# A change to a kernel

A Trainium2 kernel in raw Bass. Each change is traced through the code before it is run; then its result is given, and at the end why.

## The inputs

The reference program's inputs, by name, type and shape:

~~~text
x: float32 [3125, 128]
src: int32 [53125]
dst: int32 [53125]
edge_attr_4: float32 [53125, 4]
edge_type_64: int32 [53125]
L0_gnn_W_w: float32 [128, 128]
L0_gnn_W_b: float32 [128]
L0_gnn_a_w: float32 [4, 64]
L0_gnn_a_b: float32 [4]
L1_gnn_W: float32 [128, 128]
L2_gnn_agg_W: float32 [128, 128]
L2_gnn_agg_b: float32 [128]
L2_gnn_edge_W1: float32 [4, 128]
L2_gnn_edge_b1: float32 [128]
L2_gnn_edge_W2: float32 [128, 1]
L2_gnn_edge_b2: float32 [1]
L2_gnn_upd_W1: float32 [256, 128]
L2_gnn_upd_b1: float32 [128]
L2_gnn_upd_W2: float32 [128, 128]
L2_gnn_upd_b2: float32 [128]
L2_gnn_ln_g: float32 [128]
L2_gnn_ln_b: float32 [128]
L2_gnn_res_W: float32 [128, 128]
L3_gnn_W_self: float32 [128, 128]
L3_gnn_b_self: float32 [128]
L3_gnn_W_msg: float32 [128, 128]
L3_gnn_b_msg: float32 [128]
L3_gnn_rel_emb: float32 [64, 128]
~~~

## The kernel

This version passes the check below. Parts that the changes do not touch are left out, as marked.

~~~python
import concourse.bass as bass
from concourse import mybir
from contextlib import ExitStack
fp32 = mybir.dt.float32
bf16 = mybir.dt.bfloat16
fp32r = mybir.dt.float32r
i32 = mybir.dt.int32
ALU = mybir.AluOpType
ACT = mybir.ActivationFunctionType
AX = mybir.AxisListType.X
P = 128
F = 128
H = 4
FH = F // H
U = 4
ROW0 = F + H
KW = F + 2 * H
KB = 3
VW = ROW0 + 1
GW = 160
BT = 6
# ... lines 22 to 39 left out
def gnn_kernel(nc, ins, out):
    N = ins["x"].shape[0]
    E = ins["src"].shape[0]
    NB = -(-N // P)
    LASTR = N - (NB - 1) * P
    NN = NB * P
# ... lines 46 to 51 left out
    JN = NB + 1
    NT = NB * JN
# ... lines 54 to 56 left out
    NBATCH = -(-NT // BT)
    BANKS = -(-NB // 4)
    BP = 4 * BANKS
    KGROUPS = -(-NB // KB)
# ... lines 61 to 67 left out
    REST = SETS - SB
# ... lines 69 to 71 left out
    HBANK = (BANKS + 1) // 2
    HNB = 4 * HBANK
    QBANK = HBANK // 2
    QNB = 4 * QBANK
    PIECES = [(0, QNB), (QNB, HNB), (HNB, NB)]
    ACT1 = range(0, HNB - 4)
    ACT2 = range(NB - (NB - HNB) // 2, NB)
    assert QNB and QNB <= ACT1[-1] and HNB < ACT2[0]
    def blocks(i):
        return range(4 * i, min(4 * i + 4, NB))
    def nodes(i):
        return slice(blocks(i)[0], blocks(i)[-1] + 1)
    def piece_of(i):
        return 0 if i < QBANK else 1 if i < HBANK else 2
# ... lines 86 to 102 left out
    def batch(k):
        return range(BT * k, min(BT * k + BT, NT))
# ... lines 105 to 118 left out
    with ctx:
        def sb(name, shape, dt=fp32):
            return ctx.enter_context(nc.sbuf_tensor(name, shape, dt))
        def sem(name):
            return ctx.enter_context(nc.semaphore(name))
# ... lines 124 to 137 left out
        X = sb("X", [P, NB, F])
        XT = sb("XT", [P, NN])
# ... lines 140 to 146 left out
        SUMS = big[:, AG_0:AG_0 + NB * VW].rearrange("p (b k) -> p b k", k=VW)
        SPLIT = big[:, AG_0:AG_0 + NB * ROW0]
        NX = big[:, NX_0:NX_0 + NN].rearrange("p (b f) -> p b f", f=F)
# ... lines 150 to 161 left out
        XH = xh_r[:, 0:NN].rearrange("p (b f) -> p b f", f=F)
        XL = xl_r[:, 0:NN].rearrange("p (b f) -> p b f", f=F)
# ... lines 164 to 185 left out
        CT = NREL * 4
        ohs = ring[:, 0:3 * (2 * OH1 + CT)].rearrange("p (r n) -> p r n", r=3)
        ohx = ring[:, 3840:3840 + 2 * (2 * OH1 + CT)].rearrange("p (r n) -> p r n", r=2)
        adj = ring[:, 6400:6400 + ABUF * 4 * P].rearrange("p (r n) -> p r n", r=ABUF)
        adjf = adjf_r[:, :].rearrange("p (r n) -> p r n", r=XBUF)
        identr = identr_r[:, :]
# ... lines 192 to 197 left out
        ohd = vo[:, 3 * BT * VW:3 * BT * (VW + P)].rearrange("p (r t k) -> p r t k", r=3, t=BT)
        adj3v = vo[:, 0:3 * ACH * 2 * P].bitcast(bf16).rearrange("p (r k n) -> p r k n", r=3, k=ACH)
        PAY = vo[:, 0:PAYS * JN * CW].bitcast(bf16).rearrange("p (r c k j) -> p r c k j", r=2, k=PAYS, j=JN)
        g_row = vo[:, 0:ROW0]
# ... lines 202 to 210 left out
        g_w = vo[:, 1230:1230 + H]
        g_idx = vo[:, 1242:1243].bitcast(i32)
        g_dix = vo[:, 1244:1245].bitcast(i32)
# ... lines 214 to 219 stand in the diff
        EWS = sb("EWS", [P, NT])
        SD = sb("SD", [P, 2, NCH])
        SI = vo[:, 0:2 * NCH].bitcast(i32).rearrange("p (k c) -> p k c", k=2)
# ... lines 223 to 232 left out
        iotam = sb("iotam", [P, P])
        iotab = sb("iotab", [P, P], bf16)
        pcol = sb("pcol", [P, 1])
        pcolm = sb("pcolm", [P, 1])
        ident = sb("ident", [P, P])
# ... lines 238 to 286 left out
        S = sb("S", [4, U, P])
# ... lines 288 to 301 left out
        wself = sb("wself", [P, NB, H])
# ... lines 303 to 317 left out
        rden = sb("rden", [P, NB, H])
        st = sb("st", [P, NB, 6])
        ma = sb("ma", [P, NB])
        mb = sb("mb", [P, NB])
        mean2 = sb("mean2", [P, NB])
        eps = sb("eps", [P, 1])
        rstd = sb("rstd", [P, NB])
        shift = sb("shift", [P, NB])
# ... lines 326 to 374 left out
        place_done = sem("place_done")
        slots_cp = sem("slots_cp")
# ... lines 377 to 386 left out
        sdp_ready = sem("sdp_ready")
        gen_ready = sem("gen_ready")
# ... lines 389 to 394 stand in the diff
        hots_src = sem("hots_src")
        hots_dst = sem("hots_dst")
        gathered_up = sem("gathered_up")
        scattered = sem("scattered")
        z_step = sem("z_step")
        z_ready = sem("z_ready")
# ... lines 401 to 408 stand in the diff
        rc_out = sem("rc_out")
        norm_act = sem("norm_act")
        norm_dve = sem("norm_dve")
        var_ready = sem("var_ready")
        std_ready = sem("std_ready")
        scale_ready = sem("scale_ready")
        xt_act = sem("xt_act")
        xt_dve = sem("xt_dve")
        xp_top = sem("xp_top")
        xp_rest = sem("xp_rest")
        xp_mid = sem("xp_mid")
        xp_low = sem("xp_low")
        pairs_ready = sem("pairs_ready")
# ... lines 422 to 426 left out
        identr_ready = sem("identr_ready")
# ... lines 428 to 441 left out
        upx = sem("upx")
# ... lines 443 to 461 left out
        g_self = sem("g_self")
# ... lines 463 to 475 left out
        def norm_wait(eng, n, piece=2):
            eng.wait_ge(norm_act, 3 * n - 2 + piece)
            if piece:
                eng.wait_ge(norm_dve, 2 * n - 2 + piece)
# ... lines 480 to 488 left out
        def batch_end(k):
            return min(BT * (k + 1), NT)
# ... lines 491 to 509 left out
        def _(sp):
# ... lines 511 to 618 left out
            for piece, (b0_, b1_) in enumerate(PIECES):
                norm_wait(sp, 5, piece)
                b1_ = min(b1_, NB - 1)
# ... lines 622 to 625 left out
        def _(pool):
            G = nc.gpsimd
            G.iota(iota_i[:, :], pattern=[[1, P]], base=0, channel_multiplier=0).then_inc(iotas, 1)
            G.iota(m16_i[:, :], pattern=[[0, P // 16], [1, 16]], base=0, channel_multiplier=0).then_inc(iotas, 1)
            G.iota(pcol_i[:, :], pattern=[[0, 1]], base=0, channel_multiplier=1).then_inc(iotas, 1)
            G.iota(thr_i[:, :], pattern=[[P, NB]], base=0, channel_multiplier=0).then_inc(iotas, 1)
            pool.wait_ge(consts, 1)
            G.memset(attr[MAIN:P, :], 0.0).then_inc(pool_consts, 1)
            pool.wait_ge(pool_consts, 1)
            G.memset(zeros[:, :], 0.0).then_inc(pool_consts, 1)
            G.memset(onesb[:, :], 1.0).then_inc(pool_consts, 1)
            G.memset(SLc[:, :, :, :], 0.0).then_inc(pool_consts, 1)
            G.memset(attrS[:, :, ATT:ATW], 1.0).then_inc(pool_consts, 1)
            pool.wait_ge(iotas, 4)
            G.tensor_copy(IJ[:, :], iota_i[:, 1:JN + 1]).then_inc(pool_consts, 1)
            G.tensor_copy(IB, iota_i[:, 1:NB + 1].unsqueeze(2).to_broadcast([P, NB, CW])).then_inc(pool_consts, 1)
            pool.wait_ge(base_ready, 1)
            pool.wait_ge(fields_ready, 1)
            for b in range(NB):
                at = pool.value_load(cbi[0:1, b:b + 1], min_val=0, max_val=NCH - CW)
                G.tensor_copy(Wk[:, b, :, :], comb[:, 0:2, bass.ds(at, CW)])
                G.tensor_copy(Wp[:, b, 0, :, :, :], comb[:, 2:5, bass.ds(at, CW)].rearrange("p k c -> p c k").unsqueeze(3).to_broadcast([P, CW, 3, 2])).then_inc(win_cp, 1)
            pool.wait_ge(attr_tr, 4)
            G.tensor_copy(IN, iota_i[:, :].unsqueeze(2).to_broadcast([P, P, CW])).then_inc(pool_consts, 1)
            for h in range(2):
                cs = slice(16 * HALF[h][0], 16 * (HALF[h][-1] + 1))
                pool.wait_ge(ew_act, 3 * h + 2)
                G.tensor_tensor(ewr[:, cs], EW[:, cs], ewp[:, 0, cs], ALU.subtract).then_inc(ew_sub, 1)
                pool.wait_ge(ew_act, 3 * h + 3)
                pool.wait_ge(ew_sub, 2 * h + 1)
                G.tensor_tensor(ewp[:, 2, cs], ewr[:, cs], ewp[:, 1, cs], ALU.subtract).then_inc(ew_sub, 1)
                pool.wait_ge(ew_sub, 2 * h + 2)
                for b in (range(0, EARLY), range(EARLY, NB))[h]:
                    at = pool.value_load(cbi[0:1, b:b + 1], min_val=0, max_val=NCH - CW)
                    G.tensor_copy(Wp[:, b, 1, :, :, :], ewp[:, :, bass.ds(at, CW)].rearrange("p k c -> p c k").unsqueeze(3).to_broadcast([P, CW, 3, 2])).then_inc(win_ew, 1)
            pool.wait_ge(place_done, NB)
            G.memset(vals[:, :, :, ROW0:VW], 1.0).then_inc(ones_col, 1)
            general = general_of(pool)
            def sums_gather(L):
                wide = ROW0 if L == 0 else F
                kind, ago = min(L, 1), max(L - 1, 0) * NCH
                with pool.Fori(0, NCH) as c:
                    pool.wait_ge(g_idxs[kind], c + (ago + 1))
                    pool.sem_inc(passed, 1)
                    G.indirect_dma_start(g_row[:, 0:wide], None, tab[L],
                                         bass.IndirectOffsetOnAxis(ap=g_idx[:, 0:1], axis=0)).then_inc(g_got[kind], 16)
                    if L == 0:
                        G.indirect_dma_start(g_nd, None, ndt,
                                             bass.IndirectOffsetOnAxis(ap=g_dix[:, 0:1], axis=0)).then_inc(g_got[kind], 16)
                    if L == 3:
                        G.indirect_dma_start(g_rel, None, ins["rel_emb"],
                                             bass.IndirectOffsetOnAxis(ap=g_dix[:, 0:1], axis=0)).then_inc(g_got[kind], 16)
            with pool.If(general == 1):
                pool.wait_ge(g_tab, 16)
                with pool.Fori(0, NCH) as c:
                    pool.wait_ge(g_max_i, c + 1)
                    pool.sem_inc(passed, 1)
                    G.indirect_dma_start(g_row, None, tab[0],
# ... lines 684 to 696 stand in the diff
            pool.wait_ge(cnt_ready, 1)
            for i in range(BANKS):
                s = nodes(i)
                n = len(blocks(i))
                pool.wait_ge(gathered_up, NT + NT * (i + 1) // (BANKS + 2))
                G.tensor_tensor(bias3[:, s, :], cnt[:, s].unsqueeze(2).to_broadcast([P, n, F]),
                                bmsg[:, :].unsqueeze(1).to_broadcast([P, n, F]), ALU.mult).then_inc(bias3_step, 1)
                pool.wait_ge(bias3_step, 2 * i + 1)
                G.tensor_tensor(bias3[:, s, :], bias3[:, s, :], bself[:, :].unsqueeze(1).to_broadcast([P, n, F]), ALU.add).then_inc(bias3_step, 1)
# ... lines 706 to 708 left out
            for i in range(BANKS):
                norm_wait(pool, 3, piece_of(i))
                G.tensor_tensor(T1[:, nodes(i), :], T1[:, nodes(i), :],
                                lng[:, :].unsqueeze(1).to_broadcast([P, len(blocks(i)), F]), ALU.mult).then_inc(g_done, 1)
# ... lines 713 to 715 left out
        KEY0 = REST - (-BANKS // 2)
        NSTEP = max(NB + 3, KEY0 + KGROUPS + 2)
        def turn_steps(n):
            return [m for m in (2 * (n - REST), 2 * (n - REST) + 1) if 0 <= m < BANKS]
        def key_steps(n):
            t = n - KEY0
            return [(part, t - part) for part in range(3) if 0 <= t - part < KGROUPS]
        key_at = {}
        for n in range(NSTEP):
# ... lines 725 to 730 stand in the diff
        def pieces_by(b):
            return 2 * SB * (b - 1) // (NB - 2) if b >= 2 else 0
        def row_step(q):
            return min(4 * q + 3, NB - 1) + 2
        def xt_wait(eng, n, i):
            if i < HBANK:
                eng.wait_ge(xt_dve, (n - 1) * HBANK + i + 1)
            else:
                eng.wait_ge(xt_act, (n - 1) * (BANKS - HBANK) + i - HBANK + 1)
        @block.scalar
        def _(act):
# ... lines 742 to 757 left out
            for k in range(2):
                act.wait_ge(edge_tr, k + 1)
                C.copy(SD[:, k, :].rearrange("p (g u) -> p u g", u=U), columns(5 + k)).then_inc(edge_cp, 1)
            act.wait_ge(edge_tr, 3)
            C.copy(TY[:, :].rearrange("p (g u) -> p u g", u=U), columns(7)).then_inc(edge_cp, 1)
            for k in range(4):
                act.wait_ge(attr_tr, 1 + k)
                C.copy(attrE.rearrange("p g (u k) -> p k u g", k=4)[:, k, :, :], columns(k)).then_inc(attr_cols, 1)
            act.wait_ge(attr_cols, 4)
            C.copy(attrS[:, :, 0:16], attrE).then_inc(part_act, 1)
            act.wait_ge(part_dve, 1)
            C.copy(attrS[:, :, 16:32], attrE).then_inc(part_act, 1)
            def heads_copy(k):
                act.wait_ge(w0_tr, k + 1)
                if k == 0:
                    C.copy(W0T[:, :], bank(3)[:, 0:F]).then_inc(w0_cp, 1)
                elif k == 1:
                    C.copy(W0[:, F:KW], bank(3)[:, F:F + 2 * H]).then_inc(w0_cp, 1)
                else:
                    C.copy(WmT[:, :], bank(3)[:, 2 * P:3 * P])
                    C.copy(WsT[:, :], bank(3)[:, 3 * P:4 * P]).then_inc(w0_cp, 1)
            def attr_copy(i):
# ... lines 780 to 782 left out
                C.copy(arT[0:ATK, i % 2, :], bankb(i % 2)[0:ATK, 0:GE]).then_inc(ar_cp, 1)
            def ew_sigmoid(h):
# ... lines 785 to 788 left out
                C.activation(sg, bank(4), ACT.Sigmoid, bias=be2[:, 0:1]).then_inc(sg_ready, 1)
# ... lines 790 to 795 left out
            def ew_parts(h):
                cs = slice(16 * HALF[h][0], 16 * (HALF[h][-1] + 1))
                act.wait_ge(ew_act, 3 * h + 1)
                C.copy(ewp[:, 0, cs], EW[:, cs]).then_inc(ew_act, 1)
                act.wait_ge(ew_sub, 2 * h + 1)
                C.copy(ewp[:, 1, cs], ewr[:, cs]).then_inc(ew_act, 1)
# ... lines 802 to 823 left out
            def slots_copy(b):
                act.wait_ge(place_done, b + 1)
                v = bank(5 + b % 2)[:, 0:3 * JN].rearrange("p (k j) -> p k j", j=JN)
                C.copy(SLr[:, :, b * JN:(b + 1) * JN], v[:, 0:2, :])
                C.copy(SLc[:, :, :, even_spot(b)], v).then_inc(slots_cp, 1)
            def key_part(part, i):
# ... lines 830 to 832 left out
                s = slice(b[0], b[-1] + 1)
                if part == 0:
                    if i == 0:
                        act.wait_ge(ew_mm, SETS)
# ... lines 837 to 842 stand in the diff
                if n < NB:
                    slots_copy(n)
                if n < REST:
                    hidden_piece(2 * (SB + n) + 1)
                for m in turn_steps(n):
                    act.wait_ge(xt_tr, m + 1)
                    C.copy(XT[:, cols(m)], bank(m % 4)[:, 0:width(m)]).then_inc(xt_ready, 1)
# ... lines 850 to 853 left out
                for q in range(BANKS):
                    if n == row_step(q):
                        act.wait_ge(row_tr, q + 1)
                        if q >= 2:
# ... lines 858 to 863 stand in the diff
                each = -(-NB * H // NBATCH)
                for n in range(k * each, min(k * each + each, NB * H)):
                    b, f = n // H, n % H
# ... lines 867 to 873 stand in the diff
                C.copy(SUMS[:, b, :], bank(6 + b % 2)[:, 0:VW]).then_inc(sums_cp, 1)
            for k in range(NBATCH):
                n = len(batch(k))
                act.wait_ge(z_ready, k + 1)
                if k >= 3:
# ... lines 879 to 884 stand in the diff
            for b in range(NB):
                if NBATCH <= ((b + 1) * JN - 1) // BT + 2:
                    sums_copy(b)
            general = general_of(act)
            with act.If(general == 1):
                act.wait_ge(g_nodes, 1)
                C.activation(wself[:, :, :], zz[:, :, :], ACT.Exp).then_inc(g_self, 1)
# ... lines 892 to 907 stand in the diff
                    C.copy(XT[:, cols(i)], PS[:, cols(i)]).then_inc(xt_act, 1)
            def split(n, src, ready):
                for i in range(BANKS + 1):
                    if i < BANKS:
                        ready(i)
                        C.copy(XP[:, nodes(i), 0, :], src[:, nodes(i), :]).then_inc(xp_top, 1)
                    if i:
# ... lines 915 to 924 stand in the diff
                w = even_width(q)
                act.wait_ge(crel_tr, q + 1)
                if q >= 2:
                    act.wait_ge(crel_out[q % 2], 16 * (q // 2))
                C.copy(crel[0:NREL, q % 2, 0:w], bank(7)[0:NREL, 0:w]).then_inc(crel_cp, 1)
            for q in range(BANKS):
                w = even_width(q)
                for b in range(NB):
# ... lines 933 to 935 left out
                        act.wait_ge(applied, s - XBUF + 1)
                    C.copy(adjf[:, s % XBUF, 0:w], bank(s % 3)[:, 0:w]).then_inc(adjf_cp, 1)
# ... lines 938 to 943 stand in the diff
                C.copy(crelT[:, q % 2, 0:w // 2], bank(5 + q % 2)[:, 0:w // 2]).then_inc(crelT_cp, 1)
            rel_rows(BANKS - 1)
            normalise(2, X)
            copy_xt(1)
            for i in range(BANKS):
                act.wait_ge(mm2_add, i + 1)
                C.activation(T1[:, nodes(i), :], NX[:, nodes(i), :], ACT.Silu).then_inc(silu2, 1)
            split(1, T1, lambda i: act.wait_ge(silu2, i + 1))
            with act.If(general == 1):
                act.wait_ge(g_tab, 64)
            for i in range(BANKS):
# ... lines 955 to 968 stand in the diff
                    to, raw = to_widen(act, s)
                    C.copy(to, raw).then_inc(wide_act, 1)
            normalise(5, X)
        @block.vector
        def _(dve):
            done = [0]
            V = nc.vector
            def link(instr):
                done[0] += 1
                instr.then_inc(dve_order, 1)
                dve.wait_ge(dve_order, done[0])
            def loose(instr):
                done[0] += 1
                instr.then_inc(dve_order, 1)
                return done[0]
            def settle():
                dve.wait_ge(dve_order, done[0])
# ... lines 986 to 988 left out
            V.memset(X[:, NB - 1, :], 0.0).then_inc(padded, 1)
# ... lines 990 to 995 left out
            dve.sem_inc(consts, 1)
# ... lines 997 to 1014 left out
            dve.sem_inc(consts, 1)
# ... lines 1016 to 1065 left out
            def heads():
# ... lines 1067 to 1082 left out
                V.scalar_tensor_tensor(b0p[:, :], b0h[:, 0, :], ident[0:3, 0:1], b0p[:, :], ALU.mult, ALU.add).then_inc(heads_ready, 1)
# ... lines 1084 to 1093 left out
            dve.sem_inc(we1_ready, 1)
# ... lines 1095 to 1099 left out
            V.tensor_tensor(attrS[:, :, 32:48], attrE, attrS[:, :, 16:32], ALU.subtract).then_inc(part_dve, 1)
# ... lines 1101 to 1115 left out
            link(V.scalar_tensor_tensor(jr[:, :, :], dg[:, :, :], float(JN), sbm, ALU.mult, ALU.subtract))
            link(V.tensor_tensor(jr[:, :, :], jr[:, :, :], ov[:, :, :], ALU.mult))
            link(V.tensor_tensor(jr2[:, :, :, :].rearrange("p b c t -> p (b c) t"),
                                 jr[:, :, :].rearrange("p b c -> p (b c)").unsqueeze(2).to_broadcast([P, NBC, 2]),
                                 sbm.rearrange("p b c -> p (b c)").unsqueeze(2).to_broadcast([P, NBC, 2]), ALU.add))
            def slot_weights(b):
                dve.wait_ge(slots_cp, b + 1)
                v = bank(5 + b % 2)[:, 3 * JN:6 * JN].rearrange("p (k j) -> p j k", k=3)
                V.tensor_reduce(EWS[:, b * JN:(b + 1) * JN], v, AX, ALU.add).then_inc(ews_done, 1)
            def edge_hots(h, k, turn):
                dve.wait_ge(row_in[k][h % RBUF], 16 * ((turn * NU + h) // RBUF + 1))
                if h >= OBUF:
                    dve.wait_ge(gathered_up, turn * NT + (h - OBUF + 1) * HT)
                raw = rows0 if turn == 0 and h < RBUF else rows
                V.tensor_scalar(ohT[:, k, h % OBUF, :], raw[:, k, h % RBUF, :], pcolm[:, 0:1], None, ALU.is_equal).then_inc(hots_src, 1)
# ... lines 1131 to 1140 stand in the diff
                return [h for h in range(NU) if first_need(h) == k]
            FIRST = [h for h in units_at(0) if HT * h < 2 * BT]
            dve.wait_ge(pool_consts, 8)
            for b in range(NB):
                if b >= 2:
                    dve.wait_ge(place_done, b - 1)
                m = loose(V.tensor_tensor(ohj[:, b % 2, :, :].rearrange("p c (h t) -> p c h t", t=2), IJ2.unsqueeze(1).to_broadcast([P, CW, PJ, 2]),
                                          jr2[:, b, :, :].unsqueeze(2).to_broadcast([P, CW, PJ, 2]), ALU.is_equal))
                loose(V.tensor_tensor(LO[:, b % 2, :, :], IN, lo[:, b, :].unsqueeze(1).to_broadcast([P, P, CW]), ALU.is_equal))
                dve.wait_ge(dve_order, m)
                dve.wait_ge(win_ew, b + 1)
                for half in range(2):
                    o = V.tensor_tensor(PAY[:, b % 2, :, 3 * half:3 * half + 3, :].rearrange("p c k (h t) -> p c k h t", t=2),
                                        ohj[:, b % 2, :, :].rearrange("p c (h t) -> p c h t", t=2).unsqueeze(2).to_broadcast([P, CW, 3, PJ, 2]),
# ... lines 1155 to 1163 left out
            dve.wait_ge(mm0_cp, key_at[0, KGROUPS - 1])
# ... lines 1165 to 1167 left out
            V.tensor_tensor(SDP[:, :, 2, :], sdr[:, :, :], SDP[:, :, 1, :], ALU.subtract).then_inc(sdp_ready, 1)
# ... lines 1169 to 1181 left out
            V.tensor_scalar(exq[:, :], ident[0:4 * H, 0:4 * H], exc[:, 0:1], None, ALU.mult).then_inc(ext_ready, 1)
# ... lines 1183 to 1191 left out
            V.scalar_tensor_tensor(wself[:, :, :], zz[:, :, :], SLOPE, zz[:, :, :], ALU.mult, ALU.max).then_inc(wself_in, 1)
# ... lines 1193 to 1196 left out
            def gathered(k, c0, c1):
                n = len(batch(k))
# ... lines 1199 to 1209 stand in the diff
                dve.wait_ge(gathered_up, batch_end(k))
                zk = z[:, k % 2, 0:n, :].rearrange("p (a i) h -> p a i h", a=a)
                V.tensor_reduce(zk, gathered(k, F, F + 4 * H).rearrange("p a i (t h) -> p a i h t", t=4), AX, ALU.add).then_inc(z_step, 1)
# ... lines 1213 to 1218 left out
                if k + 1 < NBATCH:
                    dst_hots(k + 1, 0)
                dve.wait_ge(w_ready, k + 1)
                va = vals[:, k % 3, 0:n, :].rearrange("p (a i) m -> p a i m", a=a)
# ... lines 1223 to 1230 stand in the diff
                into, wide = (big[:, AG_0:AG_0 + NB * VW], VW) if L == 0 else (AG, P)
                if L:
                    dve.wait_ge(ag_ready, L * BANKS)
# ... lines 1234 to 1242 left out
                with dve.Fori(0, NCH) as c:
# ... lines 1244 to 1253 left out
                    if L == 0:
                        V.tensor_tensor(g_z, g_row[:, F:ROW0], g_nd[:, 0:H], ALU.add).then_inc(g_step[kind], 1)
# ... lines 1256 to 1258 left out
                        V.tensor_tensor(g_lz, g_lz, g_nd[:, H:2 * H], ALU.subtract).then_inc(g_step[kind], 1)
# ... lines 1260 to 1262 left out
                        V.tensor_tensor(g_vals[:, 0:F].rearrange("p (h f) -> p h f", h=H), g_row[:, 0:F].rearrange("p (h f) -> p h f", h=H),
                                        g_vals[:, F:ROW0].unsqueeze(2).to_broadcast([P, H, FH]), ALU.mult).then_inc(g_step[kind], 1)
# ... lines 1265 to 1270 left out
                    with dve.Fori(0, NB) as w:
                        V.tensor_scalar(g_oh, iota[:, :], thr[:, bass.ds(w, 1)], SD[:, 1, bass.ds(c, 1)], ALU.add, ALU.is_equal).then_inc(g_step[kind], 1)
# ... lines 1273 to 1279 left out
            with dve.If(general == 1):
# ... lines 1281 to 1283 left out
                with dve.Fori(0, NCH) as c:
# ... lines 1285 to 1287 left out
                    for h in range(H):
                        V.tensor_scalar(g_dg[:, h, :], ident[:, :], g_row[:, F + h:F + h + 1], None, ALU.mult).then_inc(g_max, 1)
                    with dve.Fori(0, NB) as w:
                        V.tensor_scalar(g_oh, iota[:, :], thr[:, bass.ds(w, 1)], SD[:, 1, bass.ds(c, 1)], ALU.add, ALU.is_equal).then_inc(g_max, 1)
# ... lines 1292 to 1301 left out
                V.tensor_copy(nodeE[:, :, 0:H], sd[:, :, :]).then_inc(g_max, 1)
                dve.wait_ge(g_max, GM + 3)
                V.scalar_tensor_tensor(nodeE[:, :, H:2 * H], mx, SLOPE, mx, ALU.mult, ALU.max).then_inc(g_max, 1)
# ... lines 1305 to 1315 stand in the diff
            norms = [0]
            def pipeline(steps, between):
                marks, due = {}, []
                for t in range(BANKS + len(steps) - 1):
                    for k in reversed(range(len(steps))):
                        i = t - k
                        if 0 <= i < BANKS:
                            if k and marks[i, k - 1]:
                                dve.wait_ge(dve_order, marks[i, k - 1])
                            marks[i, k] = steps[k](i)
                            if k == len(steps) - 1:
                                due += between.get(i, [])
                            if due:
                                due.pop(0)()
            def stats(i):
                for b in blocks(i):
                    m = loose(V.bn_stats(st[:, b, :], NX[:, b, :]))
                return m
            def normalise(dst, *steps):
                norms[0] += 1
                n = norms[0]
                def apply(some):
                    for b in some:
                        o = V.tensor_scalar(dst[:, b, :], NX[:, b, :], rstd[:, b:b + 1], shift[:, b:b + 1], ALU.mult, ALU.add)
                    o.then_inc(norm_dve, 1)
                def variance(h):
                    s = slice(HNB * h, (HNB, NB)[h])
                    settle()
                    loose(V.tensor_tensor(ma[:, s], st[:, s, 1], st[:, s, 4], ALU.subtract))
                    loose(V.tensor_tensor(mean2[:, s], st[:, s, 1], st[:, s, 4], ALU.add))
                    loose(V.tensor_tensor(mb[:, s], st[:, s, 2], st[:, s, 5], ALU.add))
                    settle()
                    link(V.tensor_tensor(ma[:, s], ma[:, s], ma[:, s], ALU.mult))
                    V.scalar_tensor_tensor(mb[:, s], ma[:, s], 0.25 * F, mb[:, s], ALU.mult, ALU.add).then_inc(var_ready, 1)
                def scale(h):
                    s = slice(HNB * h, (HNB, NB)[h])
# ... lines 1352 to 1359 stand in the diff
                dve.wait_ge(scale_ready, 2 * n)
                apply(range(HNB, ACT2[0]))
            def copy_xt(n):
                for i in range(HBANK):
                    dve.wait_ge(xt_tr, BANKS * n + i + 1)
                    V.tensor_copy(XT[:, cols(i)], PS[:, cols(i)]).then_inc(xt_dve, 1)
            def split(n, src):
                def low(i):
                    dve.wait_ge(xp_mid, BANKS * (n - 1) + i + 1)
                    V.tensor_tensor(XP[:, nodes(i), 2, :], AG[:, cols(i)].rearrange("p (b f) -> p b f", f=F), XP[:, nodes(i), 1, :], ALU.subtract).then_inc(xp_low, 1)
                for i in range(BANKS):
                    dve.wait_ge(xp_top, BANKS * n + i + 1)
                    V.tensor_tensor(AG[:, cols(i)].rearrange("p (b f) -> p b f", f=F), src[:, nodes(i), :], XP[:, nodes(i), 0, :], ALU.subtract).then_inc(xp_rest, 1)
# ... lines 1373 to 1392 stand in the diff
                                d[:, 0, :].unsqueeze(1).to_broadcast([P, P, 4]), ALU.is_equal)
                n = len(even(q))
                V.tensor_tensor(buf[:, OH1:OH1 + n * P].rearrange("p (b n t) -> p b n t", b=n, t=2),
                                iotab[:, :].rearrange("p (n t) -> p n t", t=2).unsqueeze(1).to_broadcast([P, n, P // 2, 2]),
# ... lines 1397 to 1419 stand in the diff
            with dve.If(general == 1):
                sums(1)
            def relu_add(i):
                dve.wait_ge(post, i + 1)
                return loose(V.scalar_tensor_tensor(NX[:, nodes(i), :], psum4(i), 0.0, X[:, nodes(i), :], ALU.max, ALU.add))
            normalise(X, relu_add, stats)
            copy_xt(1)
            for i in range(BANKS):
                dve.wait_ge(mm2, i + 1)
                V.tensor_tensor(NX[:, nodes(i), :], psum4(i), bagg[:, :].unsqueeze(1).to_broadcast([P, len(blocks(i)), F]), ALU.add).then_inc(mm2_add, 1)
            split(1, T1)
            for i in range(BANKS):
                dve.wait_ge(silu2, i + 1)
                dve.wait_ge(xr, i + 1)
                V.tensor_tensor(NX[:, nodes(i), :], psum4(i), bu2[:, :].unsqueeze(1).to_broadcast([P, len(blocks(i)), F]), ALU.add).then_inc(xr_add, 1)
            loose(V.tensor_tensor(X[:, :, :], X[:, :, :], lnb[:, :].unsqueeze(1).to_broadcast([P, NB, F]), ALU.add))
            def sums_out2(q):
                dve.wait_ge(scattered, NT + JN * (blocks(q)[-1] + 1))
# ... lines 1438 to 1445 left out
            for k in range(NBATCH):
# ... lines 1447 to 1453 left out
                dve.wait_ge(gathered_up, NT + batch_end(k))
                t = batch(k)
                V.tensor_tensor(vals[:, k % 3, 0:n, 0:F].rearrange("p (a i) f -> p a i f", a=a), gathered(k, 0, F),
                                EWS[:, t[0]:t[-1] + 1].rearrange("p (a i) -> p a i", a=a).unsqueeze(3).to_broadcast([P, a, n // a, F]), ALU.mult).then_inc(vals_ready, 1)
# ... lines 1458 to 1511 left out
        def _(pe):
# ... lines 1513 to 1645 left out
            for n in range(NSTEP):
# ... lines 1647 to 1652 left out
                for m in turn_steps(n):
# ... lines 1654 to 1664 left out
                    if m == 0:
                        pe.wait_ge(w0_in, 16 * W0_LOADS)
                        T.transpose(bank(3)[:, 0:F], W0[:, 0:F], ident[:, :]).then_inc(w0_tr, 1)
# ... lines 1668 to 1671 left out
                    if m == 2:
# ... lines 1673 to 1675 left out
                        T.transpose(bank(3)[:, 3 * P:4 * P], Wsr[:, :], ident[:, :]).then_inc(w0_tr, 1)
# ... lines 1677 to 1688 left out
            def gather0(k):
                if k >= 3:
                    pe.wait_ge(vals_ready, k - 2)
                for i, t in enumerate(batch(k)):
# ... lines 1693 to 1695 left out
                    for part in range(3):
                        T.matmul(PS[:, to:to + ROW0], ohT[:, 0, h % OBUF, l * P:(l + 1) * P], KP[:, source(t), part, :],
                                 start=part == 0, stop=part == 2)
# ... lines 1699 to 1705 stand in the diff
                    if j == 0 and b >= 2:
                        pe.wait_ge(sums_cp, b - 1)
                    T.matmul(bank(6 + b % 2)[:, 0:VW], ohd[:, k % 3, i, :], vals[:, k % 3, i, :],
                             start=j == 0, stop=j == JN - 1).then_inc(scattered, 1)
            def node_extremes():
                pe.wait_ge(ext_ready, 1)
                pe.wait_ge(ew_act, 4)
                T.transpose(bank(4)[0:4 * H, 0:P], ext[:, :], ident[:, :]).then_inc(ext_tr, 1)
# ... lines 1714 to 1754 left out
            T.transpose(bank(7)[0:NB, 0:P], rc[:, :], ident[:, :]).then_inc(rc_tr, 1)
# ... lines 1756 to 1792 left out
            def apply1(s):
# ... lines 1794 to 1804 left out
                if b == NB - 1:
                    if q == 0:
                        pe.wait_ge(identr_ready, 1)
# ... lines 1808 to 1831 left out
            def x_transposed(n):
                for i in range(BANKS):
                    if i in (0, QBANK, HBANK):
                        norm_wait(pe, 2 * n, piece_of(i))
# ... lines 1836 to 1846 left out
            dense(mm2, lambda i: xt_wait(pe, 1, i), [(XT, Wagg[:, :])])
            dense(xr, lambda i: pe.wait_ge(mm2_add, i + 1), [(XT, Wres[:, :])])
            for i in range(BANKS):
                pe.wait_ge(xr_add, i + 1)
                T.matmul(PS[:, cols(i)], Wu1[:, 0, :], XT[:, cols(i)], start=True, stop=True).then_inc(upx, 1)
# ... lines 1852 to 1854 left out
            def gather2(k):
                if k >= 3:
                    pe.wait_ge(vals_ready, NBATCH + k - 2)
                for i, t in enumerate(batch(k)):
                    h, l = t // HT, t % HT
                    pe.wait_ge(hots_src, 2 * NU + h + 1)
                    to = spot(k, i)
                    for part in range(3):
                        o = T.matmul(PS[:, to:to + F], ohT[:, 0, h % OBUF, l * P:(l + 1) * P], XP[:, source(t), part, :],
# ... lines 1864 to 1870 stand in the diff
                    q = b // 4
                    if j == 0 and b % 4 == 0 and q >= 2:
                        pe.wait_ge(ag_ready, 1 * BANKS + q - 1)
                    T.matmul(bank(6 + q % 2)[:, (b % 4) * P:(b % 4 + 1) * P], vals[:, k % 3, i, 0:F], ohd[:, k % 3, i, :],
                             start=j == 0, stop=j == JN - 1).then_inc(scattered, 1)
            gather2(0)
            gather2(1)
            for k in range(NBATCH):
                if k + 2 < NBATCH:
# ... lines 1880 to 1896 left out
            dense(xr, lambda i: xt_wait(pe, 2, i), [(XT, WsT[:, :])])
            pe.wait_ge(xr_add, 2 * BANKS)
            pe.wait_ge(xp_rest, 3 * BANKS)
# ... lines 1900 to 1937 left out
~~~

## The check

Each version is built for the chip and then run in the instruction-level simulator with its race detector on. The run must end, and the outputs must be finite and agree with the reference within bounds. A version can fail by a data race, a semaphore race, a deadlock, NaN or inf, wrong values, a read of memory that it has not written, or a refusal by the build. The simulator fills memory that was never written with NaN and refuses most reads of bytes that still belong to an earlier tile. The race detector takes semaphore waits and drains, with what follows from them, as order. Queue order serves between TensorE's matmuls and transposes, except in the row-tile case below; on another engine it does not order a compute instruction's write after an earlier compute instruction's read, whatever the distance. It also counts as data races, when nothing orders them, two engines on one PSUM bank and 32-partition quadrant, reads included; two matmuls from different row tiles of one tiling mode into one bank and quadrant; and two Pool instructions in which different Q7 cores both read or both write the same 16 partitions, the cores being counted from each operand's start partition. A wait on an engine's compute instruction covers its earlier compute instructions. Most reads of SBUF or PSUM bytes last written under another tensor's name are refused, padding included.

## Change 1, to the kernel above

~~~diff
--- before.py
+++ after.py
@@ -214,6 +214,8 @@
         g_dcl = vo[:, 1246:1247]
         mx = vo[:, 1300:1300 + NB * H].rearrange("p (b h) -> p b h", h=H)
         nodeE = vo[:, 1410:1410 + NB * 2 * H].rearrange("p (b k) -> p b k", k=2 * H)
+        SLr2 = XT[:, 1152:1152 + NT].bitcast(bf16).rearrange("p (t d) -> p t d", d=2)
+        ohb = XT[:, 0:1152].bitcast(bf16).rearrange("p (r t k) -> p r t k", r=3, t=BT)
         SLc = sb("SLc", [P, 3, JN, BP], bf16)
         SLr = sb("SLr", [P, 2, NT], bf16)
         SLd = vo[:, 1700:1700 + JN * BP].bitcast(bf16).rearrange("p (j b t) -> p j b t", j=JN, t=2)
@@ -389,6 +391,7 @@
         wself_in = sem("wself_in")
         wself_ready = sem("wself_ready")
         wk_ready = sem("wk_ready")
+        own_done = sem("own_done")
         ones_col = sem("ones_col")
         dve_order = sem("dve_order")
         row_in = [[sem(f"row_in{k}_{r}") for r in range(RBUF)] for k in range(2)]
@@ -401,8 +404,7 @@
         w_ready = sem("w_ready")
         vals_ready = sem("vals_ready")
         sums_cp = sem("sums_cp")
-        div_done = sem("div_done")
-        x_added = sem("x_added")
+        hots_wide = sem("hots_wide")
         cnt_ready = sem("cnt_ready")
         rc_tr = sem("rc_tr")
         rc_cp = sem("rc_cp")
@@ -684,13 +686,11 @@
                                          bass.IndirectOffsetOnAxis(ap=g_idx[:, 0:1], axis=0)).then_inc(g_max_got, 16)
                 pool.wait_ge(g_tab, 32)
                 sums_gather(0)
-                pool.wait_ge(wk_ready, 1)
+                pool.wait_ge(wk_ready, BANKS)
+                pool.wait_ge(own_done, 1)
                 pool.wait_ge(g_self, 1)
                 G.tensor_tensor(NX.rearrange("p b (h f) -> p b h f", h=H), T0[:, :, 0:F].rearrange("p b (h f) -> p b h f", h=H),
                                 wself[:, :, :].unsqueeze(3).to_broadcast([P, NB, H, FH]), ALU.mult).then_inc(g_self, 1)
-            for i in range(BANKS):
-                pool.wait_ge(div_done, i + 1)
-                G.tensor_tensor(NX[:, nodes(i), :], NX[:, nodes(i), :], X[:, nodes(i), :], ALU.add).then_inc(x_added, 1)
             with pool.If(general == 1):
                 pool.wait_ge(g_tab, 48)
                 sums_gather(1)
@@ -725,6 +725,7 @@
             for step in key_steps(n):
                 key_at[step] = len(key_at) + 1
         KEYS = 3 * KGROUPS
+        TWICE = max(NB - 2, KEY0 + KGROUPS - 1)
         def hid(n):
             r = n % 8
             return kp[:, 2 * r * GE:2 * (r + 1) * GE].bitcast(fp32)
@@ -837,6 +838,17 @@
                     C.copy(T0[:, s, :], v[:, :, 0:ROW0])
                     C.copy(sd[:, s, :], v[:, :, ROW0:KW])
                 C.copy(KP[:, s, part, :], v[:, :, 0:ROW0]).then_inc(mm0_cp, 1)
+            def slots_twice(some):
+                ts = slice(some[0] * JN, (some[-1] + 1) * JN)
+                n = len(some) * JN
+                act.wait_ge(slots_cp, some[-1] + 1)
+                C.copy(SLr2[:, ts, :], SLr[:, 1, ts].unsqueeze(2).to_broadcast([P, n, 2])).then_inc(pairs_ready, 1)
+            def hots_widened(k, turn):
+                n = len(batch(k))
+                act.wait_ge(hots_dst, turn * NBATCH + k + 1)
+                if k >= 3:
+                    act.wait_ge(scattered, turn * NT + batch_end(k - 3))
+                C.copy(ohd[:, k % 3, 0:n, :], ohb[:, k % 3, 0:n, :]).then_inc(hots_wide, 1)
             for n in range(NSTEP):
                 if n < REST:
                     hidden_piece(2 * (SB + n))
@@ -858,6 +870,11 @@
                             act.wait_ge(row_out[q % 2], 16 * (q // 2))
                         m = len(blocks(q)) * JN
                         C.copy(rowsb[0:m, q % 2, :, :], bankb(7)[0:m, 0:2 * P].rearrange("p (k l) -> p k l", k=2)).then_inc(row_cp, 1)
+                if n == TWICE:
+                    slots_twice(range(0, NB - 1))
+            slots_twice(range(NB - 1, NB))
+            act.wait_ge(place_done, NB)
+            hots_widened(0, 0)
             act.wait_ge(wself_in, 1)
             C.activation(wself[:, :, :], wself[:, :, :], ACT.Exp, bias=negc[:, 0:1]).then_inc(wself_ready, 1)
             def own_values(k):
@@ -867,7 +884,7 @@
                     if n == 0:
                         act.wait_ge(wself_ready, 1)
                     o = C.activation(NX[:, b, f * FH:(f + 1) * FH], T0[:, b, f * FH:(f + 1) * FH], ACT.Copy, scale=wself[:, b, f:f + 1])
-                    if n == NB * H - 1:
+                    if f == H - 1 and (b % 4 == 3 or b == NB - 1):
                         o.then_inc(wk_ready, 1)
             def sums_copy(b):
                 act.wait_ge(scattered, (b + 1) * JN)
@@ -879,6 +896,8 @@
                     act.wait_ge(scattered, batch_end(k - 3))
                 C.activation(vals[:, k % 3, 0:n, F:ROW0], lz[:, k % 2, 0:n, :], ACT.Exp, bias=negc[:, 0:1]).then_inc(w_ready, 1)
                 own_values(k)
+                if k + 1 < NBATCH:
+                    hots_widened(k + 1, 0)
                 for b in range(NB):
                     if k == ((b + 1) * JN - 1) // BT + 2:
                         sums_copy(b)
@@ -892,16 +911,20 @@
                 with act.Fori(0, NCH) as c:
                     act.wait_ge(g_step[0], c * (7 + 2 * NB) + 8)
                     C.activation(g_vals[:, F:ROW0], g_lz, ACT.Exp).then_inc(g_exp, 1)
+            def deviations(n, h):
+                s = slice(*((0, HNB), (HNB, NB))[h])
+                act.wait_ge(var_ready, 2 * n - 1 + h)
+                C.activation(rstd[:, s], mb[:, s], ACT.Sqrt, bias=eps[:, 0:1], scale=1.0 / F).then_inc(std_ready, 1)
+            def scaled_rows(dst, some):
+                for b in some:
+                    o = C.activation(dst[:, b, :], NX[:, b, :], ACT.Identity, bias=shift[:, b:b + 1], scale=rstd[:, b:b + 1])
+                    if b in (QNB - 1, ACT1[-1], ACT2[-1]):
+                        o.then_inc(norm_act, 1)
             def normalise(n, dst):
-                for h, (b0_, b1_) in enumerate(((0, HNB), (HNB, NB))):
-                    act.wait_ge(var_ready, 2 * n - 1 + h)
-                    C.activation(rstd[:, b0_:b1_], mb[:, b0_:b1_], ACT.Sqrt, bias=eps[:, 0:1], scale=1.0 / F).then_inc(std_ready, 1)
+                for h in range(2):
+                    deviations(n, h)
                     act.wait_ge(scale_ready, 2 * n - 1 + h)
-                    for b in (ACT1, ACT2)[h]:
-                        o = C.activation(dst[:, b, :], NX[:, b, :], ACT.Identity, bias=shift[:, b:b + 1], scale=rstd[:, b:b + 1])
-                        if b == QNB - 1:
-                            o.then_inc(norm_act, 1)
-                    o.then_inc(norm_act, 1)
+                    scaled_rows(dst, (ACT1, ACT2)[h])
             def copy_xt(n):
                 for i in range(HBANK, BANKS):
                     act.wait_ge(xt_tr, BANKS * n + i + 1)
@@ -915,10 +938,20 @@
                         act.wait_ge(xp_rest, BANKS * n + i)
                         C.copy(XP[:, nodes(i - 1), 1, :], AG[:, cols(i - 1)].rearrange("p (b f) -> p b f", f=F)).then_inc(xp_mid, 1)
             C.copy(SLd, SLc[:, 1, :, :].unsqueeze(3).to_broadcast([P, JN, BP, 2])).then_inc(pairs_ready, 1)
-            normalise(1, X)
-            for i in range(BANKS):
-                norm_wait(act, 1, piece_of(i))
+            def round_rows(n, i):
+                norm_wait(act, n, piece_of(i))
                 C.copy(XH[:, nodes(i), :], X[:, nodes(i), :]).then_inc(xp_top, 1)
+            for h in range(2):
+                deviations(1, h)
+            act.wait_ge(scale_ready, 1)
+            scaled_rows(X, range(0, QNB))
+            for i in range(QBANK):
+                round_rows(1, i)
+            scaled_rows(X, range(QNB, HNB - 4))
+            for i in range(QBANK, HBANK - 1):
+                round_rows(1, i)
+            act.wait_ge(scale_ready, 2)
+            scaled_rows(X, ACT2)
             act.wait_ge(rc_tr, 1)
             C.copy(crow[:, :], bank(7)[0:NB, 0:P]).then_inc(rc_cp, 1)
             def rel_rows(q):
@@ -938,6 +971,8 @@
                     if s >= ABUF:
                         act.wait_ge(adj_out[s % ABUF], 16 * (s // ABUF))
                     C.copy(adj[:, s % ABUF, 0:w], bank(s % 3)[:, 0:w]).then_inc(adj_cp, 1)
+                    if q == 0 and b % 2 == 0 and HBANK - 1 + b // 2 < BANKS:
+                        round_rows(1, HBANK - 1 + b // 2)
                     if q and b == 4:
                         rel_rows(q - 1)
                 act.wait_ge(rel_mm, (q + 1) * NB)
@@ -955,14 +990,17 @@
                 act.wait_ge(upx, i + 1)
                 act.wait_ge(xp_rest, BANKS + i + 1)
                 C.activation(T1f[:, cols(i)], PS[:, cols(i)], ACT.Identity, bias=bu1[:, 0:1]).then_inc(upx_cp, 1)
+            act.wait_ge(upx, BANKS)
+            slots_twice(range(0, NB))
+            for k in range(NBATCH):
+                hots_widened(k, 1)
             for i in range(BANKS):
                 act.wait_ge(up1_sum, i + 1)
                 C.activation(T1f[:, cols(i)], T1f[:, cols(i)], ACT.Silu).then_inc(up1_act, 1)
             normalise(3, T1)
             normalise(4, X)
             for i in range(BANKS):
-                norm_wait(act, 4, piece_of(i))
-                C.copy(XH[:, nodes(i), :], X[:, nodes(i), :]).then_inc(xp_top, 1)
+                round_rows(4, i)
             copy_xt(2)
             for s in range(BANKS * NB):
                 if on_act(s):
@@ -1131,10 +1169,12 @@
             def dst_hots(k, turn):
                 n = len(batch(k))
                 if k >= 3:
-                    dve.wait_ge(scattered, turn * NT + batch_end(k - 3))
+                    dve.wait_ge(hots_wide, turn * NBATCH + k - 2)
                 t = batch(k)
-                V.tensor_tensor(ohd[:, k % 3, 0:n, :], iotam[:, :].unsqueeze(1).to_broadcast([P, n, P]),
-                                SLr[:, 1, t[0]:t[-1] + 1].unsqueeze(2).to_broadcast([P, n, P]), ALU.is_equal).then_inc(hots_dst, 1)
+                dve.wait_ge(pairs_ready, 4 if turn else 1 + (t[-1] >= (NB - 1) * JN))
+                V.tensor_tensor(ohb[:, k % 3, 0:n, :].rearrange("p t (h d) -> p t h d", d=2),
+                                iotab[:, :].rearrange("p (h d) -> p h d", d=2).unsqueeze(1).to_broadcast([P, n, P // 2, 2]),
+                                SLr2[:, t[0]:t[-1] + 1, :].unsqueeze(2).to_broadcast([P, n, P // 2, 2]), ALU.is_equal).then_inc(hots_dst, 1)
             def first_need(h):
                 return max(0, (HT * h) // BT - 4)
             def units_at(k):
@@ -1199,11 +1239,32 @@
                 a = -(-n // 3)
                 v = PS[:, (k % 3) * 1024:(k % 3) * 1024 + 512 * a].rearrange("p (a m) -> p a m", a=a)
                 return v[:, :, 0:GW * min(n, 3)].rearrange("p a (i m) -> p a i m", m=GW)[:, :, :, c0:c1]
-            dve.wait_ge(place_done, NB - 1)
             dst_hots(0, 0)
             for h in units_at(0)[len(FIRST):]:
                 for f in range(2):
                     edge_hots(h, f, 0)
+            def divisors(i, s, after):
+                after(V.tensor_tensor(rden[:, s, :], SUMS[:, s, F:ROW0], wself[:, s, :], ALU.add))
+                after(V.reciprocal(rden[:, s, :], rden[:, s, :]))
+            def add_own(i, s, after):
+                after(V.tensor_tensor(NX[:, s, :], SUMS[:, s, 0:F], NX[:, s, :], ALU.add))
+            def divide(i, s, after):
+                h4 = NX[:, s, :].rearrange("p b (h f) -> p b h f", h=H)
+                after(V.tensor_tensor(h4, h4, rden[:, s, :].unsqueeze(3).to_broadcast([P, s.stop - s.start, H, FH]), ALU.mult))
+            def add_x(i, s, after):
+                after(V.tensor_tensor(NX[:, s, :], NX[:, s, :], X[:, s, :], ALU.add))
+            def row_stats(i, s, after):
+                for b in range(s.start, s.stop):
+                    after(V.bn_stats(st[:, b, :], NX[:, b, :]))
+            OWN = (divisors, add_own, divide, add_x, row_stats)
+            def own_from(i):
+                return ((blocks(i)[-1] + 1) * JN - 1) // BT + 3
+            def own_group(i, step):
+                if step == 0:
+                    dve.wait_ge(sums_cp, blocks(i)[-1] + 1)
+                    dve.wait_ge(wk_ready, i + 1)
+                if 0 <= step < len(OWN):
+                    OWN[step](i, nodes(i), loose if step == len(OWN) - 1 else link)
             for k in range(NBATCH):
                 n = len(batch(k))
                 a = -(-n // 3)
@@ -1223,8 +1284,12 @@
                 V.tensor_tensor(va[:, :, :, 0:F].rearrange("p a i (h f) -> p a i h f", h=H),
                                 gathered(k, 0, F).rearrange("p a i (h f) -> p a i h f", h=H),
                                 va[:, :, :, F:ROW0].unsqueeze(4).to_broadcast([P, a, n // a, H, FH]), ALU.mult).then_inc(vals_ready, 1)
-            dve.wait_ge(sums_cp, NB)
-            dve.wait_ge(wk_ready, 1)
+                for i in range(BANKS):
+                    own_group(i, k - own_from(i))
+            for i in range(BANKS):
+                for step in range(max(0, NBATCH - own_from(i)), len(OWN)):
+                    own_group(i, step)
+            dve.sem_inc(own_done, 1)
             def sums(L):
                 kind, K, past = min(L, 1), gen_own(L), gen_past(L)
                 each = 32 if L in (0, 3) else 16
@@ -1305,11 +1370,17 @@
                 dve.wait_ge(g_max, GM + 4)
                 V.tensor_tensor(zz[:, :, :], zz[:, :, :], nodeE[:, :, H:2 * H], ALU.subtract).then_inc(g_nodes, 1)
                 sums(0)
+                own_count = [2]
+                def in_turn(instr):
+                    own_count[0] += 1
+                    instr.then_inc(g_self, 1)
+                    dve.wait_ge(g_self, own_count[0])
                 dve.wait_ge(g_self, 2)
-            link(V.tensor_tensor(rden[:, :, :], SUMS[:, :, F:ROW0], wself[:, :, :], ALU.add))
+                for step in OWN:
+                    step(0, slice(0, NB), in_turn)
             loose(V.tensor_scalar(rc[:, :], SUMS[:, :, ROW0], 1.0, None, ALU.max))
             loose(V.tensor_scalar(cnt[:, :], SUMS[:, :, ROW0], 1.0, None, ALU.min))
-            link(V.reciprocal(rden[:, :, :], rden[:, :, :]))
+            settle()
             V.reciprocal(rc[:, :], rc[:, :]).then_inc(cnt_ready, 1)
             def psum4(i):
                 return PS[:, cols(i)].rearrange("p (b f) -> p b f", f=F)
@@ -1352,8 +1423,14 @@
                     dve.wait_ge(std_ready, 2 * n - 1 + h)
                     link(V.reciprocal(rstd[:, s], rstd[:, s]))
                     V.scalar_tensor_tensor(shift[:, s], mean2[:, s], -0.5, rstd[:, s], ALU.mult, ALU.mult).then_inc(scale_ready, 1)
-                pipeline(steps, {HBANK - 1: [lambda: variance(0), lambda: scale(0)]})
-                variance(1)
+                if steps:
+                    pipeline(steps, {HBANK - 1: [lambda: variance(0), lambda: scale(0)]})
+                    variance(1)
+                else:
+                    variance(0)
+                    variance(1)
+                    set_hots(0, NB, ohx[:, 0, :])
+                    scale(0)
                 dve.wait_ge(scale_ready, 2 * n - 1)
                 apply(range(ACT1[-1] + 1, HNB))
                 scale(1)
@@ -1373,20 +1450,6 @@
                     if i:
                         low(i - 1)
                 low(BANKS - 1)
-            def add_own(i):
-                return loose(V.tensor_tensor(NX[:, nodes(i), :], SUMS[:, nodes(i), 0:F], NX[:, nodes(i), :], ALU.add))
-            def divide(i):
-                h4 = NX[:, nodes(i), :].rearrange("p b (h f) -> p b h f", h=H)
-                V.tensor_tensor(h4, h4, rden[:, nodes(i), :].unsqueeze(3).to_broadcast([P, len(blocks(i)), H, FH]), ALU.mult).then_inc(div_done, 1)
-            def pause(i):
-                pass
-            def stats_after(sem_):
-                def step(i):
-                    dve.wait_ge(sem_, i + 1)
-                    return stats(i)
-                return step
-            normalise(X, add_own, divide, pause, stats_after(x_added))
-            V.tensor_copy(identr, ident[:, :]).then_inc(identr_ready, 1)
             def set_hots(q, j, buf):
                 d = SLc[:, :, j, 4 * q:4 * q + 4]
                 V.tensor_tensor(buf[:, 0:OH1].rearrange("p (n b) -> p n b", b=4), IN1[:, :, :],
@@ -1397,23 +1460,27 @@
                                 SLd[:, j, 4 * q:4 * q + n, :].unsqueeze(2).to_broadcast([P, n, P // 2, 2]), ALU.is_equal)
                 V.tensor_tensor(buf[:, 2 * OH1:2 * OH1 + CT].rearrange("p (n b) -> p n b", b=4), IN1[:, P - NREL:P, :],
                                 d[:, 2, :].unsqueeze(1).to_broadcast([P, NREL, 4]), ALU.is_equal).then_inc(ohs_ready, 1)
-            dve.wait_ge(pairs_ready, 1)
+            dve.wait_ge(pairs_ready, 3)
+            normalise(X)
+            V.tensor_copy(identr, ident[:, :]).then_inc(identr_ready, 1)
             def sums_out1(q):
                 dve.wait_ge(acc, q + 1)
                 V.tensor_copy(AG[:, even_cols(q)], bank(3 + q % 2)[:, 0:even_width(q)]).then_inc(ag_ready, 1)
             for q in range(BANKS):
                 if q >= 2:
                     dve.wait_ge(rel_mm, (q - 1) * NB)
-                set_hots(q, NB, ohx[:, q % 2, :])
+                if q:
+                    set_hots(q, NB, ohx[:, q % 2, :])
                 for b in range(NB):
                     s = q * NB + b
                     if s >= 3:
                         dve.wait_ge(rel_mm, s - 2)
                     set_hots(q, b, ohs[:, s % 3, :])
-                    if q == 0 and b == 1:
+                    if q == 0:
                         for i in range(BANKS):
-                            dve.wait_ge(xp_top, i + 1)
-                            V.tensor_tensor(XL[:, nodes(i), :], X[:, nodes(i), :], XH[:, nodes(i), :].bitcast(fp32), ALU.subtract).then_inc(xp_rest, 1)
+                            if b == min(1 + i, NB - 1):
+                                dve.wait_ge(xp_top, i + 1)
+                                V.tensor_tensor(XL[:, nodes(i), :], X[:, nodes(i), :], XH[:, nodes(i), :].bitcast(fp32), ALU.subtract).then_inc(xp_rest, 1)
                     if q and b == 4:
                         sums_out1(q - 1)
             sums_out1(BANKS - 1)
@@ -1699,7 +1766,7 @@
                     T.matmul(PS[:, to + ROW0:to + ROW0 + 3 * H], ohT[:, 1, h % OBUF, l * P:(l + 1) * P],
                              SDP[:, t // JN, :, :].rearrange("p t h -> p (t h)"), start=True, stop=True).then_inc(gathered_up, 1)
             def scatter0(k):
-                pe.wait_ge(hots_dst, k + 1)
+                pe.wait_ge(hots_wide, k + 1)
                 pe.wait_ge(vals_ready, k + 1)
                 for i, t in enumerate(batch(k)):
                     b, j = t // JN, t % JN
@@ -1864,7 +1931,7 @@
                                      start=part == 0, stop=part == 2)
                     o.then_inc(gathered_up, 1)
             def scatter2(k):
-                pe.wait_ge(hots_dst, NBATCH + k + 1)
+                pe.wait_ge(hots_wide, NBATCH + k + 1)
                 pe.wait_ge(vals_ready, NBATCH + k + 1)
                 for i, t in enumerate(batch(k)):
                     b, j = t // JN, t % JN
~~~

### Trace

1. The hunks, in order.
   - New views on XT: `SLr2` (columns 1152 to 1152+NT) and `ohb` (0 to 1152), bf16.
   - Semaphores: `own_done` and `hots_wide` in, `div_done` and `x_added` out.
   - Pool: the general branch waits `wk_ready` BANKS and `own_done`; the X-add loop goes.
   - `TWICE`; ACT helpers `slots_twice` and `hots_widened`, with calls in the step loop, before the batches and in each batch.
   - `wk_ready` rises once per bank of blocks.
   - ACT normalise is split; `round_rows` writes XH interleaved with scaling and the adjacency copies; turn 1 widens after `upx`.
   - DVE `dst_hots` writes `ohb`; the own-row steps move into the batch loop; the general branch repeats them on `g_self`.
   - `normalise(X)` has a form without steps; `set_hots(0, NB, ...)` moves into it; the XL subtractions spread over b.
   - PE `scatter0` and `scatter2` wait `hots_wide`.

2. Sizes. NB is printed only as `-(-N // P)`. `QNB <= ACT1[-1]` demands HBANK of at least 3, so BANKS is at least 5. Take NB=20 for tracing: JN=21, NT=420, NBATCH=70, BANKS=5, HNB=12, QNB=4, NN=2560. `ohb` holds 3*6*128=2304 bf16, exactly 1152 fp32 columns. `SLr2` holds 840 bf16 in 420 columns, ending at 1572, below 2560. The views keep XT's name, so the name rule is met.

3. Is XT still read when the views are first written? `TWICE = max(NB - 2, KEY0 + KGROUPS - 1)` is the step of `(0, KGROUPS-1)` or later. By then ACT has copied the last part-0 product out of PSUM, in `key_part`, and that needs PE's XT matmuls finished. Parts 1 and 2 copy `v[:, :, 0:ROW0]` again. Whether their matmuls read XT is in left-out PE lines; the printed code shows no such read. The DVE writes `ohb` after `dve.wait_ge(pairs_ready, ...)`, so it follows ACT's position. `slots_cp` at `some[-1]+1` covers both SLr copies.

4. `pairs_ready` values: blocks 0 to NB-2 give 1, the last block 2, SLd 3, the second `slots_twice` 4. `dst_hots` waits 1, or 2 where `t[-1] >= (NB - 1) * JN`, and 4 in turn 1; DVE waits 3 before `normalise(X)`. All increments are ACT's, in order. No ambiguity.

5. Removed `dve.wait_ge(place_done, NB - 1)`: does anything lose its order? Value 1 needs `slots_cp` NB-1, which needs `place_done` NB-1, so DVE keeps it. The new writer of `ohd` is ACT, in `vo`, where PAY was. ACT waits `place_done` NB, and `hots_dst` 1 covers every earlier DVE instruction. Closed.

6. Slots in turn 0. `dst_hots(3)` waits `hots_wide` 1, after widening batch 0. `hots_widened(3)` waits `scattered` 6, after batch 0's matmuls read `ohd`. For batch 16, DVE waits `hots_wide` 14 and ACT waits `scattered` 84. The last, batch 69, waits `hots_wide` 67 and `scattered` 402. PE reads `ohd` only after `hots_wide` k+1.

7. Can ACT, DVE and PE form a cycle? ACT at k widens k+1, needing `hots_dst` k+2. DVE issues `dst_hots(k + 1, 0)` before `dve.wait_ge(w_ready, k + 1)`, so it does not wait for that ACT step. `scattered` through batch k-2 needs `vals_ready` k-1, already issued. A new block b on PE needs `sums_cp` b-1: b=4 starts in batch 14, needing `sums_copy(2)`, issued by ACT at k=(62//6)+2=12. ACT first requires batch 14 when widening batch 17 at k=16. No cycle.

8. Own rows. `own_from(0)` = 83//6+3 = 16; `sums_copy(3)` runs at k=15. `each` = ceil(80/70) = 2, so `wk_ready` 1 comes at n=15, k=7. The middle group i=2 starts at 251//6+3=44. Group 4 gives 72, beyond 69, so the tail runs all five steps after `sums_cp` 20. Group 3 starts at 58 and ends at 62; its tail range(12,5) is empty. The increments at b=3,7,11,15,19 make exactly 5.

9. Steps within a group: `divisors`, `add_own`, `divide` and `add_x` use `link`, each waiting for itself. `row_stats` uses `loose`, and `variance` begins with `settle()`. The Trainium skill warns that a DVE read straight after a write may be stale without a semaphore; these waits supply it. X is added before `normalise(X)` writes it, and that order follows from `link` and, for ACT, `scale_ready`.

10. General branch. `dve.sem_inc(own_done, 1)` rises on the sequencer, perhaps before the loose `bn_stats` reads of NX end. Does Pool overwrite NX too soon? Pool also waits `g_self` 1, which ACT raises after `g_nodes`, raised by a later DVE tensor instruction. A wait on that covers the reads. `in_turn` starts at 2 after DVE waits 2, so its values 3, 4, ... cannot be met by the ACT or Pool increments.

11. First normalise. DVE raises `var_ready` 1 and 2, emits the hots, then `scale(0)` waits `std_ready` 1. ACT does both square roots before waiting `scale_ready` 1. No circle. `set_hots` and SLd exist before the call. The order of `ohs_ready` increments stays: row NB of q=0 first, and `if q:` skips its repeat. `norm_act` rises at b=3, 7 and 19, three as before.

12. `round_rows`: i=0 waits `norm_act` 1; i=1 waits `norm_act` 2 and `norm_dve` 1, which DVE raises after `scale(0)` alone. i=2, 3, 4 run after the adjacency copies b=0, 2, 4. DVE subtracts i=0..4 at b=1..5. At b=5 it needs `xp_top` 5, hence ACT's b=4 copy, hence hots s=4, emitted one trip earlier. PE's `apply1` waits are left out. If each block waits only for its own bank, blocks 4 to 7 need `xp_rest` 2, produced at b=2. A wait for all banks at the first apply could stall, but no printed line shows one.

13. Turn 1. ACT waits `upx` BANKS; PE issued both dense passes over XT before those matmuls, and they complete in program order by the Trainium skill's TensorE page. So SLr2 and `ohb` may overwrite XT. DVE issues `xr_add` before the batch loop, so `upx` does not wait on `dst_hots` as far as printed. ACT then widens all batches in sequence; `up1_sum` is consumed later. DVE's and PE's printed waits inside the loop ask ACT only for `hots_wide`. `copy_xt(2)` comes after normalise 4, beyond the last `scattered`, so it cannot overwrite live hots.

14. Operands. `ohb`, `iotab` and `SLr2` are SBUF bf16 with shapes [P,n,64,2]. ACT widens SBUF bf16 to SBUF fp32. `cnt` and `rc` are settled before the reciprocal, and `cnt_ready` covers both. Pool loses only the X-add, with both of its semaphores.

15. Weighing. No fault is established on the printed lines. The riskiest new access is the reuse of XT for SLr2 and `ohb`, closed by `if n == TWICE:` with `pairs_ready` in turn 0 and by `act.wait_ge(upx, BANKS)` in turn 1. What remains unseen are PE's residual matmuls and `apply1`'s waits. A pass is forecast.

Verdict before the run: it passes the check (chance of passing: 77 in 100).

### Result

The version passed the check. It also gave the right result on a Trainium2 chip.

## Why change 1 passed

A near version failed with a data race:

~~~text
RaceCondition: Single-core race (core 0)
READ(SLr) without proper synchronization with prior op WRITE(SLr) which is Activation instruction #259, but this READ is only synchronized with Activation instructions through #257.
Prior Instruction I-2652 : ACT TensorCopy wait:S[place_done]>=24 out=[dt.bfloat16@SLr_set+598:[[1300, 128], [650, 2], [1, 26]]] in=[dt.float32@PS_set+3072:[[4096, 128], [1, 52]]] 
Current Instruction I-2658 : ACT TensorCopy out=[dt.bfloat16@XT_set+2304:[[6400, 128], [1, 1248]]] in=[dt.bfloat16@SLr_set+650:[[1300, 128], [1, 624], [0, 2]]]  update:S[pairs_ready]++1
  F
~~~

From that version to this one:

~~~diff
--- before.py
+++ after.py
@@ -842,4 +842,5 @@
                 ts = slice(some[0] * JN, (some[-1] + 1) * JN)
                 n = len(some) * JN
+                act.wait_ge(slots_cp, some[-1] + 1)
                 C.copy(SLr2[:, ts, :], SLr[:, 1, ts].unsqueeze(2).to_broadcast([P, n, 2])).then_inc(pairs_ready, 1)
             def hots_widened(k, turn):
@@ -944,6 +945,9 @@
                 deviations(1, h)
             act.wait_ge(scale_ready, 1)
-            for i in range(HBANK - 1):
-                scaled_rows(X, blocks(i))
+            scaled_rows(X, range(0, QNB))
+            for i in range(QBANK):
+                round_rows(1, i)
+            scaled_rows(X, range(QNB, HNB - 4))
+            for i in range(QBANK, HBANK - 1):
                 round_rows(1, i)
             act.wait_ge(scale_ready, 2)
~~~

The easiest place to break is `slots_twice`. On ACT it reads `SLr`, which ACT itself wrote in `slots_copy`. What holds it is `act.wait_ge(slots_cp, some[-1] + 1)`: `slots_cp` rises on the SLc copy issued just after the SLr copy, and the check's rule is that a wait on an engine's compute instruction covers its earlier compute instructions.

The near version lacked that line. Its message fits exactly: NT is 650 and JN 26, so NB is 25. The write at offset 598 is 23*26, block 23, under `place_done` 24. The read starts at plane 1 (650) and takes 624 = 24*26 elements, which is `range(0, NB - 1)`. So I-2658 reads I-2652's block, ordered only through #257 while the write is #259. With the line, the wait is for `slots_cp` 24.

The second hunk prevents another fault, not run. `scaled_rows(X, blocks(0))` covers rows 0 to 3, while `norm_act` first rises at `QNB - 1` = 7. `round_rows(1, 0)` would then wait for an increment that ACT issues only later. Scaling `range(0, QNB)` first gives it.

The trace in hindsight. The forecast was right. Step 3 decided it by citing the `slots_cp` wait, though step 15 ranked the reuse of XT as riskiest. Step 3 is false in "covers both SLr copies": each `slots_copy` makes one SLr copy, holding two planes, and one SLc copy. Step 4 miscounts in "the second `slots_twice`": the call that raises `pairs_ready` to 4 is the third, in turn 1, though the value is right. Step 13 is too narrow in "only for `hots_wide`": in turn 1 `dst_hots` also waits for `pairs_ready` 4, which ACT raises before it widens any batch of that turn, so no cycle follows. The counts in steps 6 to 8 recount correctly for the assumed NB=20; the message gives 25, hence BANKS 7. Steps 11 and 12 name `norm_act` 1 and its row, but never say that ACT must scale through that row before waiting. Steps 3, 12 and 13 rested partly on left-out PE lines, and step 14 did not ask whether `iotab` may replace `iotam`, whose fills are left out. The pass settles these for the simulator, and the chip run gave the right result.

To carry over. When a change adds a read on ACT of what ACT wrote shortly before, look for a semaphore wait covering the last write. When a loop with waits on its own engine's increments is re-split, check that each increment is issued before its wait.
